# A change to a kernel

A Trainium2 kernel in raw Bass for eight cores. Each change is traced through the code before it is run; then its result is given, and at the end why.

## The inputs

From the reference program:

~~~python
kernel_name = 'mk_seq_postln_d1_jaxref_2048_d12554'
def setup_inputs(seed: int = 0):
    np.random.seed(seed)
    _w = jnp.asarray
    def _L0_attn_setup():
        import jax, jax.numpy as jnp
        import numpy as np
        B, S, H = (4, 2048, 2048)
        key = jax.random.key(seed)
        k1, k2, k3 = jax.random.split(key, 3)
        xav_qkv = float(np.sqrt(6.0 / (H + 3 * H)))
        xav_out = float(np.sqrt(6.0 / (H + H)))
        return {'hidden_states': jax.random.normal(k1, (B, S, H), dtype=jnp.float32), 'w_qkv': jax.random.uniform(k2, (3 * H, H), minval=-xav_qkv, maxval=xav_qkv, dtype=jnp.float32), 'b_qkv': jnp.zeros((3 * H,), dtype=jnp.float32), 'w_out': jax.random.uniform(k3, (H, H), minval=-xav_out, maxval=xav_out, dtype=jnp.float32), 'b_out': jnp.zeros((H,), dtype=jnp.float32)}
    _L0_attn_in = _L0_attn_setup()
    def _L0_ffn_setup():
        import jax, jax.numpy as jnp
        import numpy as np
        BLOCK = 64
        def dequant4bit(q, scale):
            return (q.astype(jnp.float32) - 7.5) * jnp.repeat(scale, BLOCK, axis=1)
        key = jax.random.key(seed)
        ks = jax.random.split(key, 11)
        B, S, D, H, R = (4, 2048, 2048, 8192, 16)
        return {'x1': jax.random.normal(ks[0], (B, S, D), jnp.float32), 'w_up_q': jax.random.randint(ks[1], (H, D), 0, 16, dtype=jnp.int32), 'w_up_scale': jax.random.uniform(ks[2], (H, D // BLOCK), jnp.float32) * 0.02, 'b_up': jax.random.normal(ks[3], (H,), jnp.float32) * 0.01, 'w_up_lora_a': jax.random.normal(ks[4], (D, R), jnp.float32) * 0.02, 'w_up_lora_b': jax.random.normal(ks[5], (R, H), jnp.float32) * 0.02, 'w_down_q': jax.random.randint(ks[6], (D, H), 0, 16, dtype=jnp.int32), 'w_down_scale': jax.random.uniform(ks[7], (D, H // BLOCK), jnp.float32) * 0.02, 'b_down': jax.random.normal(ks[8], (D,), jnp.float32) * 0.01, 'w_down_lora_a': jax.random.normal(ks[9], (H, R), jnp.float32) * 0.02, 'w_down_lora_b': jax.random.normal(ks[10], (R, D), jnp.float32) * 0.02}
    _L0_ffn_in = _L0_ffn_setup()
    _d = {
        "L0_attn_hidden_states": _L0_attn_in["hidden_states"],
        "L0_attn_w_qkv": _L0_attn_in["w_qkv"],
        "L0_attn_b_qkv": _L0_attn_in["b_qkv"],
        "L0_attn_w_out": _L0_attn_in["w_out"],
        "L0_attn_b_out": _L0_attn_in["b_out"],
        "L0_ffn_w_up_q": _L0_ffn_in["w_up_q"],
        "L0_ffn_w_up_scale": _L0_ffn_in["w_up_scale"],
        "L0_ffn_b_up": _L0_ffn_in["b_up"],
        "L0_ffn_w_up_lora_a": _L0_ffn_in["w_up_lora_a"],
        "L0_ffn_w_up_lora_b": _L0_ffn_in["w_up_lora_b"],
        "L0_ffn_w_down_q": _L0_ffn_in["w_down_q"],
        "L0_ffn_w_down_scale": _L0_ffn_in["w_down_scale"],
        "L0_ffn_b_down": _L0_ffn_in["b_down"],
        "L0_ffn_w_down_lora_a": _L0_ffn_in["w_down_lora_a"],
        "L0_ffn_w_down_lora_b": _L0_ffn_in["w_down_lora_b"],
    }
    _x0 = _d["L0_attn_hidden_states"]
    _d["L0_attn_hidden_states"] = jax.random.normal(jax.random.fold_in(jax.random.key(seed), 1), (4, 2048, 2048), dtype=_x0.dtype)
    del _x0
    return _d
~~~

## The kernel

This version passes the check below. Parts that the changes do not touch are left out, as marked.

~~~python
import contextlib
import numpy as np
import concourse.bass as bass
import concourse.mybir as mybir
from concourse.bass_utils import run_bass_kernel_spmd
F32 = mybir.dt.float32
BF16 = mybir.dt.bfloat16
I8 = mybir.dt.int8
AF = mybir.ActivationFunctionType
ALU = mybir.AluOpType
AX = mybir.AxisListType
EPS = 1e-5
D, T, TO, FF, R = 2048, 2048, 1024, 8192, 16
DC = D // 128
NT = TO // 128
RSQH = float(1.0 / np.sqrt(D))
NGRP = 4
SCRATCH = 4096
def build_program():
    nc = bass.Bass("TRN2", target_bir_lowering=False, dynamic_dma_scratch_size=SCRATCH)
    dram = nc.dram_tensor
    xq = dram("xq", [4, 128, 4, TO], F32, kind="ExternalInput")
    xo = dram("xo", [4, 128, 4, TO], F32, kind="ExternalInput")
    xk = dram("xk", [8, 128, DC, 2, 128], F32, kind="ExternalInput")
    xr = dram("xr", [NT, 128, D], F32, kind="ExternalInput")
# ... lines 26 to 30 left out
    bo = dram("bo", [1, D], F32, kind="ExternalInput")
# ... lines 32 to 42 left out
    LIMIT = 224960
    ARENA = nc.bump_sbuf(LIMIT)[0]
    SIZES = {F32: 4, BF16: 2, I8: 1}
    A0, B0, C0, D0, L0 = 0, 65536, 131072, 163840, 196608
    def at(name, shape, dtype, off):
        cols = int(np.prod(shape[1:]))
        assert off % 32 == 0 and off + cols * SIZES[dtype] <= LIMIT, name
        return nc.alloc_sbuf_tensor_at(name, shape, dtype, offset=ARENA + off)
# ... lines 51 to 54 left out
    s_z = [at(f"s_z{i}", [128, D], F32, A0 + 8192 * i if i < 5 else B0 + 8192 * (i - 5)) for i in range(NT)]
# ... lines 56 to 79 left out
    s_w0 = at("s_w0", [128, 4, 512], F32, C0 + 16384)
    s_wq = at("s_wq", [128, 2, 4, 4, 512], BF16, D0)
    s_g = at("s_g", [128, DC, TO], BF16, D0)
    s_px = at("s_px", [128, DC, TO], BF16, D0)
    s_x1t = at("s_x1t", [128, NT, 4, DC, 32], BF16, D0)
    s_wd = [[at(f"s_wd{db}{hf}", [128, 8, 512], BF16, off) for hf, off in enumerate(offs)]
            for db, offs in enumerate(((A0 + 40960, A0 + 49152), (A0 + 57344, B0 + 57344),
                                       (D0, D0 + 8192), (D0 + 16384, D0 + 24576)))]
    s_ss = at("s_ss", [128, 2, 4, 8, 128], BF16, L0)
    s_u = at("s_u", [128, 2, 2, 512], F32, L0 + 16384)
    s_p = at("s_p", [128, 2, T], BF16, L0 + 16384)
    s_ca = [at("s_ca0", [128, 512], F32, L0 + 24576), at("s_ca1", [128, 512], F32, B0 + 32768)]
    s_bo = at("s_bo", [128, D], F32, L0 + 8192)
    s_wu = at("s_wu", [128, 4, DC, 128], BF16, L0)
    s_q8u = at("s_q8u", [128, 2, DC, 128], I8, L0 + 16384)
    s_su = at("s_su", [128, 2, 128], F32, L0 + 20480)
    s_adn = at("s_adn", [128, 64, 32], BF16, L0 + 21504)
    M0 = L0 + 26624
    s_bqkv = at("s_bqkv", [128, 3 * DC], F32, M0)
    s_bup = at("s_bup", [128, 64], F32, M0 + 192)
    s_one = at("s_one", [128, 1], F32, M0 + 448)
    s_eps = at("s_eps", [128, 1], F32, M0 + 480)
    s_c = at("s_c", [128, 16], F32, M0 + 512)
    s_mx = at("s_mx", [128, 2, 4], F32, M0 + 576)
    s_sm = at("s_sm", [128, 2, 4], F32, M0 + 608)
    s_m1 = at("s_m1", [128, 2, 8], F32, M0 + 640)
    s_bn = at("s_bn", [128, NT, 4, 6], F32, M0 + 704)
    s_mv = at("s_mv", [128, NT, 8], F32, M0 + 1472)
    def quads(ahead):
        out = []
        for x in range(0, 8, 2):
            if x == 0 or x > ahead:
                for n in range(x, max(x + 2, ahead + 2) if x == 0 else x + 2):
                    out += [(n, 1), (n, 2)]
            out += [(x, 6), (x, 5), (x + 1, 6), (x + 1, 5), (x, 7), (x, 3), (x + 1, 7), (x + 1, 3), (x, 4), (x + 1, 4)]
        return out
    G, PX, CT = 0, 1, 2
    orders = [quads(0), quads(2), quads(0)]
    done = [{k: 56 * s + n + 1 for n, k in enumerate(orders[s])} for s in range(3)]
    pt_c = s_pt[:, :, :, :, :].rearrange("p n a c j -> p c (n a) j")
    tp_c = [s_tp[:, k].rearrange("p n a c j -> p c (n a) j") for k in range(3)]
    x1_c = s_x1t[:, :, :, :, :].rearrange("p n a c j -> p c (n a) j")
    g_n = s_g[:, :, :].rearrange("p c (n q) -> p c n q", q=128)
    px_n = s_px[:, :, :].rearrange("p c (n q) -> p c n q", q=128)
    ct_n = s_ct[:, :, :, :].rearrange("p n c q -> p c n q")
    NDMA = 4
    with contextlib.ExitStack() as stack:
        en = stack.enter_context
        pb = [en(nc.psum_tensor(f"pb{i}", [128, 512], F32)) for i in range(8)]
        def S(name):
            return en(nc.semaphore(name))
        def SS(name, n):
            return [S(f"{name}{i}") for i in range(n)]
        d_bias, d_bup = S("d_bias"), S("d_bup")
        d_x0, d_xp = SS("d_x0_", 4), [None] + SS("d_xp", 3)
        d_w0, d_wq = SS("d_w0_", 4), [[None] + SS("d_wq0_", 3)] + [SS(f"d_wq{g}_", 4) for g in range(1, 4)]
        d_wkv, d_xo, d_xk = SS("d_wkv", 8), SS("d_xo", 4), SS("d_xk", 8)
        d_wo = SS("d_wo", 8)
        d_pt, d_xr, d_x1t = SS("d_pt", NDMA), SS("d_xr", NT), SS("d_x1t", NDMA)
        v_tp, v_pt, a_pt, v_tx, v_xc, a_xc, a_x1b = (S(n) for n in ("v_tp", "v_pt", "a_pt", "v_tx", "v_xc", "a_xc", "a_x1b"))
        d_bo, d_bd, d_adn, d_aup, d_bupl, d_bdnl = (S(n) for n in ("d_bo", "d_bd", "d_adn", "d_aup", "d_bupl", "d_bdnl"))
        v_nrm0, v_bns = S("v_nrm0"), S("v_bns")
        d_q8u, d_su = SS("d_q8u", 2), SS("d_su", 2)
        d_q8d, d_sd = SS("d_q8d", 3), SS("d_sd", 2)
        d_y = SS("d_y", 2)
        v_const, v_x0, a_w0 = S("v_const"), S("v_x0"), S("a_w0")
        p_q, a_q, v_q = S("p_q"), S("a_q"), S("v_q")
        v_cacc, p_c, v_c = S("v_cacc"), S("p_c"), S("v_c")
        p_st = S("p_st")
        a_p1, a_p6, a_p5, a_c21 = S("a_p1"), S("a_p6"), S("a_p5"), S("a_c21")
        v_c11, v_c22, v_c12 = S("v_c11"), S("v_c22"), S("v_c12")
        v_s1, v_s2, v_s3, v_s4, v_tt = S("v_s1"), S("v_s2"), S("v_s3"), S("v_s4"), S("v_tt")
        p_s, v_mx, v_sm, a_exp, v_nrm = S("p_s"), S("v_mx"), S("v_sm"), S("a_exp"), S("v_nrm")
        g_bo, p_o, v_z, v_bn, a_std, v_ln, v_x1b, a_x1 = (S(n) for n in ("g_bo", "p_o", "v_z", "v_bn", "a_std", "v_ln", "v_x1b", "a_x1"))
        p_t1, a_t1, v_wu, p_wu, p_up, a_up = (S(n) for n in ("p_t1", "a_t1", "v_wu", "p_wu", "p_up", "a_up"))
        v_bd, v_wd, p_t2, v_t2, p_dn, v_dn = (S(n) for n in ("v_bd", "v_wd", "p_t2", "v_t2", "p_dn", "v_dn"))
        v_bn2, a_std2, v_ln2, v_y, a_y = (S(n) for n in ("v_bn2", "a_std2", "v_ln2", "v_y", "a_y"))
        LAST = NGRP - 1
        def last_order():
            out = [(i, db) for i in range(4) for db in (0, 1)]
            out += [(i, db) for i in range(4) for db in (2, 3)]
            return out + [(i, db) for i in range(4, NT) for db in range(4)]
        def wait_pt(e, tiles):
            for n in tiles:
                if n < NDMA:
                    e.wait_ge(d_pt[n], 256)
                else:
                    e.wait_ge(v_pt, 8 * (n - NDMA + 1))
                    e.wait_ge(a_pt, 8 * (n - NDMA + 1))
        def wait_x1(e, tiles):
            for n in tiles:
                if n < NDMA:
                    e.wait_ge(d_x1t[n], 256)
                else:
                    e.wait_ge(v_xc, 8 * (n - NDMA + 1))
                    e.wait_ge(a_xc, 8 * (n - NDMA + 1))
        def gpsimd_prog(e):
            e.wait_ge(d_w0[0], 16)
            for n in range(1, 4):
                e.dma_start(s_wq[:, 0, n, :, :], wq[0, n, :, :, :]).then_inc(d_wq[0][n], 16)
            for g in range(1, 4):
                e.dma_start(s_xq[:, 4 * g:4 * g + 4, :], xq[g, :, :, :]).then_inc(d_xp[g], 16)
                for n in range(4):
                    if g >= 2:
                        e.wait_ge(p_q, 32 * (g - 2) + 8 * (n + 1))
                    e.dma_start(s_wq[:, g % 2, n, :, :], wq[g, n, :, :, :]).then_inc(d_wq[g][n], 16)
            for j in range(4):
                e.dma_start(s_wk[j][:, :, :, :], wk[j, :, :, :, :]).then_inc(d_wkv[j], 16)
            e.wait_ge(v_q, 96)
            for j in range(4, 8):
                e.dma_start(s_wk[j][:, :, :, :], wk[j, :, :, :, :]).then_inc(d_wkv[j], 16)
            for j in range(4):
                e.wait_ge(p_st, done[G][(j // 2 * 2 + 1, 4)])
                e.wait_ge(v_s4, j // 2 * 2 + 2)
                e.dma_start(s_xo[:, 4 * j:4 * j + 4, :], xo[j, :, :, :]).then_inc(d_xo[j], 16)
            e.wait_ge(p_st, 56)
            for j in range(4):
                e.dma_start(s_xk[j][:, :, :, :], xk[j, :, :, :, :]).then_inc(d_xk[j], 16)
            e.wait_ge(p_s, 32)
            for j in range(5, 8):
                e.dma_start(s_xk[j][:, :, :, :], xk[j, :, :, :, :]).then_inc(d_xk[j], 16)
            wait_pt(e, range(NT))
            e.dma_start(s_xk[4][:, :, :, :], xk[4, :, :, :, :]).then_inc(d_xk[4], 16)
            for j in range(4):
                e.dma_start(s_wv[j][:, :, :, :], wv[j, :, :, :, :]).then_inc(d_wkv[j], 16)
            e.wait_ge(p_st, 112)
            for j in (0, 1, 2, 3, 4):
                e.dma_start(s_wo0[:, 2 * j:2 * j + 2, :], wo[j, :, :, :]).then_inc(d_wo[j], 16)
            for j in (4, 5):
                e.wait_ge(p_st, done[CT][(1, 4)])
                e.dma_start(s_wv[j - 4][:, :, :, :], wv[j, :, :, :, :]).then_inc(d_wkv[j], 16)
            for j in (5, 6):
                e.dma_start(s_wo1[:, 2 * j - 10:2 * j - 8, :], wo[j, :, :, :]).then_inc(d_wo[j], 16)
            for j in (6, 7):
                e.wait_ge(p_st, done[CT][(3, 4)])
                e.dma_start(s_wv[j - 4][:, :, :, :], wv[j, :, :, :, :]).then_inc(d_wkv[j], 16)
            e.dma_start(s_wo1[:, 4:6, :], wo[7, :, :, :]).then_inc(d_wo[7], 16)
            e.wait_ge(p_st, 168)
            e.wait_ge(d_bo, 16)
            e.dma_start(s_adn[:, :, :], adn[:, :, :]).then_inc(d_adn, 16)
            for i in range(NT):
                e.wait_ge(d_xr[i], 16)
                e.tensor_add(s_z[i][:, :], s_z[i][:, :], s_bo[:, :]).then_inc(g_bo, 1)
            wait_x1(e, range(0, 2))
            e.dma_start(s_aup[:, :, :], aup[:, :, :]).then_inc(d_aup, 16)
            wait_x1(e, range(2, 6))
            e.dma_start(s_bdnl[:, :], bdnl[:, :]).then_inc(d_bdnl, 16)
            wait_x1(e, range(6, NT))
            e.dma_start(s_bupl[:, :, :], bupl[:, :, :]).then_inc(d_bupl, 16)
        def load_up(e, u):
            if u >= 2:
                e.wait_ge(v_wu, u - 1)
            e.dma_start(s_q8u[:, u % 2, :, :], upq[u, :, :].rearrange("p (c m) -> p c m", m=128)).then_inc(d_q8u[u % 2], 16)
            e.dma_start(s_su[:, u % 2, :], ups[u, :, :]).then_inc(d_su[u % 2], 16)
        def load_dn(e, n):
# ... lines 235 to 244 left out
                e.wait_ge(v_wd, n - 2)
            e.dma_start(s_q8d[:, n % 3, :, :], dnq[g, db, hf, :, :].rearrange("p (c m) -> p c m", m=512)).then_inc(d_q8d[n % 3], 16)
        def sync_prog(e):
            for c in range(4):
                e.dma_start(s_x0[:, c, :], xq[0, :, c, :]).then_inc(d_x0[c], 16)
            e.dma_start(s_bqkv[:, :], bqkv[:, :]).then_inc(d_bias, 16)
            e.dma_start(s_bup[:, :], bup[:, :]).then_inc(d_bup, 16)
            for n in range(NDMA):
                e.wait_ge(v_tp, n + 1)
                for a in range(4):
                    for m in range(4):
                        e.dma_start(s_pt[32 * m:32 * m + 32, n, a], s_pu[32 * a:32 * a + 32, n % 2, m]).then_inc(d_pt[n], 16)
            for i in (4, 0, 1):
                if i == 4:
                    e.wait_ge(p_s, 32)
                else:
                    e.wait_ge(p_st, done[CT][(5, 4)])
                e.dma_start(s_z[i][:, :], xr[i, :, :]).then_inc(d_xr[i], 16)
            e.wait_ge(p_st, done[CT][(7, 3)])
            e.wait_ge(v_c12, 24)
            e.wait_ge(v_c22, 24)
            e.dma_start(s_bo[:, :], bo[0:1, :].to_broadcast([128, D])).then_inc(d_bo, 16)
            e.wait_ge(p_st, 168)
            for i in (2, 3, 5, 6, 7):
                e.dma_start(s_z[i][:, :], xr[i, :, :]).then_inc(d_xr[i], 16)
            load_up(e, 0)
            load_up(e, 1)
            load_up(e, 2)
            load_up(e, 3)
            for i in range(NDMA):
                e.wait_ge(v_tx, i + 1)
                for a in range(4):
                    for m in range(4):
                        e.dma_start(s_x1t[32 * m:32 * m + 32, i, a], s_xu[i][32 * a:32 * a + 32, m]).then_inc(d_x1t[i], 16)
            wait_x1(e, range(2, 4))
            e.dma_start(s_bd[:, :], bd[0:1, :].to_broadcast([128, D])).then_inc(d_bd, 16)
            n = 0
            for g in range(NGRP):
                for q in range(4):
                    k = (0, 1, 1, 2)[q] if g == 0 else 1
                    for _ in range(k):
                        load_dn(e, n)
                        n += 1
                    if 4 * g + q + 1 < 16:
# ... lines 289 to 293 left out
            for m, i in enumerate(range(NT)):
                e.wait_ge(v_y, i + 1)
                e.dma_start(y[i * 128:i * 128 + 128, 0:1024], s_z[i][:, 0:1024]).then_inc(d_y[0], 16)
                e.wait_ge(a_y, i + 1)
                e.dma_start(y[i * 128:i * 128 + 128, 1024:2048], s_z[i][:, 1024:2048]).then_inc(d_y[1], 16)
            e.wait_ge(d_y[0], 16 * NT)
            e.wait_ge(d_y[1], 16 * NT)
        def quads_pe(e, s, w, d_w, act, tt):
            half = (slice(0, 16), slice(16, 32)) if s == PX else (slice(0, 512), slice(512, 1024))
            for x, p in orders[s]:
# ... lines 304 to 306 left out
                if p == 1:
                    e.wait_ge(d_w[x], 32 if s == CT else 16)
                    if x >= 4:
                        e.wait_ge(a_c21, k - 3)
# ... lines 311 to 318 left out
                elif p == 2:
                    if x >= 4:
                        e.wait_ge(v_c12, k - 3)
                    elif s == G:
                        e.wait_ge(v_q, 96 - 3 + x)
                    elif s == PX:
                        e.wait_ge(a_exp, 29 + x)
                    else:
                        e.wait_ge(v_c12, 8 + 5 + x)
                        e.wait_ge(a_c21, 16)
                    out, lhs, rhs = cb, wx[:, 8:16, 0, :], act[:, 8:16, half[0]]
# ... lines 330 to 348 left out
                else:
                    e.wait_ge(v_c22, k + 1)
                    if x == 0:
                        e.wait_ge(v_tt, (4, 20, 28)[s])
                    out, lhs, rhs = a, wx[:, 8:16, 1, :], tt[3]
                for c in range(8):
# ... lines 355 to 360 left out
                    mm = e.matmul(out[:, :], lhs[:, c, :], rhs[:, c], start=(c == 0 and p in (1, 2, 5)),
                                  stop=(c == 7), skip_group_check=True)
                mm.then_inc(p_st, 1)
        def tensor_prog(e):
            for c in range(4):
# ... lines 366 to 390 left out
            for n in range(NT):
                if n == 1:
                    e.wait_ge(v_cacc, 2 * DC)
                    e.wait_ge(v_const, 2)
                    e.wait_ge(v_c12, 8)
                    for i in range(NT):
                        mm = e.matmul(pb[7][:, i:i + 1], s_ca[i // 4][:, i % 4 * 128:i % 4 * 128 + 128], s_one[:, 0:1],
                                      start=True, stop=True)
                    mm.then_inc(p_c, 1)
                for kb in range(4):
                    k = 4 * n + kb
                    if k < 8:
                        if k < 4:
                            e.wait_ge(a_c21, 5 + k)
                        else:
                            e.wait_ge(v_c12, 1 + k)
                        if k == 7:
                            e.wait_ge(v_c, 2)
                    else:
                        e.wait_ge(a_exp, k - 7)
                    for c in range(DC):
# ... lines 412 to 417 left out
                        if n == 4 and kb == 0 and c == 0:
                            e.wait_ge(v_c12, 8)
                            e.wait_ge(v_c22, 8)
                        s_x = s_xq if kb < 2 else s_xo
                        mm = e.matmul(pb[k % 8][:, :], s_g[:, c, n * 128:n * 128 + 128],
# ... lines 423 to 449 left out
            for g in range(NGRP):
                for Q in range(4 * g, 4 * g + 4):
                    for b in range(2):
# ... lines 453 to 455 left out
                        for j in range(4):
# ... lines 457 to 459 left out
                            if Q == 0:
                                e.wait_ge(v_z, 24 + bank + 1)
                                if b == 1 and j < 2:
                                    e.wait_ge(a_t1, j + 1)
# ... lines 464 to 472 left out
                        if k == 0:
                            e.wait_ge(d_aup, 16)
                            for bb in range(2):
                                e.wait_ge(v_z, 28 + bb + 1)
                                if bb == 1:
                                    wait_x1(e, range(4, NT))
# ... lines 479 to 482 left out
                                mm.then_inc(p_t1, 1)
                            e.wait_ge(d_bupl, 16)
                            e.wait_ge(a_t1, 1)
                        for j in range(4):
# ... lines 487 to 489 left out
                def low_rank_in():
                    e.wait_ge(a_up, 32 * g + 32)
                    for b in range(2):
                        for s in range(4):
                            for j in range(4):
                                c = 4 * s + j
                                mm = e.matmul(pb[6 + b][32 * j:32 * j + 32, :], s_adn[:, 16 * g + c, :],
                                              s_x2[:, c, b * 512:b * 512 + 512], start=(s == 0), stop=(s == 3),
                                              tile_position=(0, 32 * j))
                        mm.then_inc(p_t2, 1)
                order = last_order() if g == LAST else [(i, db) for db in range(4) for i in range(NT)]
                for n, (i, db) in enumerate(order):
# ... lines 502 to 519 left out
                    if n == 2:
                        e.wait_ge(d_bdnl, 16)
                        e.wait_ge(v_t2, 2 * NGRP)
                    for m in range(3) if n == 2 else range(n, n + 1 if n > 2 else n):
# ... lines 524 to 526 left out
        def quads_act(e, s, dest):
            if s == CT:
                e.wait_ge(d_bias, 16)
            for x, p in orders[s]:
# ... lines 531 to 533 left out
                if p in (2, 3, 7):
                    continue
                e.wait_ge(p_st, done[s][(x, p)])
                if p == 1:
                    if s == PX and x < 2:
# ... lines 539 to 541 left out
                    if x >= 2 and not (s == PX and x < 4):
                        e.wait_ge(v_c22, k - 1)
                    if s > 0 and x < 2 and s != PX:
                        e.wait_ge(v_c22, k - 1)
                    sem, out, src, row = a_p1, u15, a, x
                elif p == 6:
                    if x >= 2 or s == CT:
                        e.wait_ge(v_c12, k - 1)
                    sem, out, src, row = a_p6, u2, a, x
                elif p == 5:
                    e.wait_ge(v_c11, k + 3 if s == PX and x < 2 else k + 1)
                    sem, out, src, row = a_p5, u15, cb, 8 + x
                else:
# ... lines 555 to 561 left out
        def copy_p(e, n):
            e.wait_ge(v_tp, n + 1)
            for a in range(2, 4):
                for m in range(4):
                    e.activation(s_pt[32 * m:32 * m + 32, n, a], s_pu[32 * a:32 * a + 32, n % 2, m], AF.Copy).then_inc(a_pt, 1)
        def copy_x1(e, n):
            e.wait_ge(v_tx, n + 1)
            for a in range(2, 4):
                for m in range(4):
                    e.activation(s_x1t[32 * m:32 * m + 32, n, a], s_xu[n][32 * a:32 * a + 32, m], AF.Copy).then_inc(a_xc, 1)
        def scalar_prog(e):
            for c in range(4):
# ... lines 574 to 577 left out
            for t in range(32):
                e.wait_ge(p_q, t + 1)
                e.activation(s_qacc[:, t, :], pb[t % 8][:, :], AF.Copy).then_inc(a_q, 1)
            quads_act(e, G, g_n)
            for n in range(NT):
# ... lines 583 to 587 left out
                p_v = s_p[:, n % 2, :].rearrange("p (m c i) -> p c m i", m=4, i=32)
                for kb in range(4):
                    e.activation(p_v[:, 4 * kb:4 * kb + 4], pb[(4 * n + kb) % 8][:, :].rearrange("p (c m i) -> p c m i", m=4, i=32), AF.Exp,
                                 bias=s_m1[:, n % 2, 2:3], scale=RSQH,
                                 accum_out=s_sm[:, n % 2, kb:kb + 1]).then_inc(a_exp, 1)
            copy_p(e, NT - 1)
            quads_act(e, PX, px_n)
            quads_act(e, CT, ct_n)
            e.wait_ge(v_const, 2)
            for i in range(NT):
                e.wait_ge(v_bn, 5 * i + 5)
                e.activation(s_mv[:, i, 2:3], s_mv[:, i, 1:2], AF.Sqrt, bias=s_eps[:, 0:1]).then_inc(a_std, 1)
                if i < NT - 1:
                    e.wait_ge(v_ln, 2 * i + 2)
                    e.activation(s_x1b[:, i, :].rearrange("p (m c k) -> p c m k", m=4, k=32),
                                 s_z[i][:, :].rearrange("p (c m k) -> p c m k", m=4, k=32), AF.Identity,
                                 bias=s_mv[:, i, 4:5], scale=s_mv[:, i, 3:4]).then_inc(a_x1b, 1)
                    e.wait_ge(a_x1b, i + 1)
                else:
                    e.wait_ge(v_x1b, 1)
                if i >= NDMA:
                    copy_x1(e, i)
                e.activation(s_z[i][:, :], s_z[i][:, :], AF.Identity, bias=s_mv[:, i, 4:5],
                             scale=s_mv[:, i, 3:4]).then_inc(a_x1, 1)
            e.wait_ge(d_bup, 16)
            for b in range(2):
                e.wait_ge(p_t1, b + 1)
                e.activation(s_t1[:, b * 512:b * 512 + 512], pb[4 + b][:, :], AF.Copy).then_inc(a_t1, 1)
            for g in range(NGRP):
                for Q in range(4 * g, 4 * g + 4):
                    for b in range(2):
                        k = 2 * Q + b
                        for j in range(4):
# ... lines 621 to 626 left out
            for i in range(NT):
                e.wait_ge(v_bn2, 5 * i + 5)
                e.activation(s_mv[:, i, 2:3], s_mv[:, i, 1:2], AF.Sqrt, bias=s_eps[:, 0:1]).then_inc(a_std2, 1)
                e.wait_ge(v_ln2, 2 * i + 2)
                e.activation(s_z[i][:, 1024:2048], s_z[i][:, 1024:2048], AF.Identity, bias=s_mv[:, i, 4:5],
                             scale=s_mv[:, i, 3:4]).then_inc(a_y, 1)
        def sums_w(e, s, x0, w, d_w):
            k = 8 * s + x0
            if x0 > 0:
                e.wait_ge(p_st, done[s][(x0 - 1, 3)])
            elif s > 0:
                e.wait_ge(p_st, done[s - 1][(7, 3)])
            for x in (x0, x0 + 1):
                wx, ss = w[x % len(w)], s_ss[:, x % 2]
                e.wait_ge(d_w[x], 32 if s == CT else 16)
                e.tensor_add(ss[:, 0], wx[:, 0:8, 1, :], wx[:, 8:16, 1, :]).then_inc(v_s1, 1)
                e.wait_ge(v_s1, 8 * s + x + 1)
                e.tensor_sub(ss[:, 1], ss[:, 0], wx[:, 0:8, 0, :]).then_inc(v_s2, 1)
            for x in (x0, x0 + 1):
                wx, ss = w[x % len(w)], s_ss[:, x % 2]
                e.tensor_sub(ss[:, 2], wx[:, 0:8, 0, :], wx[:, 0:8, 1, :]).then_inc(v_s3, 1)
            for x in (x0, x0 + 1):
                wx, ss = w[x % len(w)], s_ss[:, x % 2]
                e.wait_ge(v_s2, 8 * s + x + 1)
                e.tensor_sub(ss[:, 3], wx[:, 8:16, 0, :], ss[:, 1]).then_inc(v_s4, 1)
        def sums_t(e, k, act, c0, c1, t1, t2, t3):
            lo, hi = slice(0, 512), slice(512, 1024)
            e.tensor_sub(t3[:, c0:c1], act[:, 8 + c0:8 + c1, hi], act[:, c0:c1, hi]).then_inc(v_tt, 1)
            e.wait_ge(v_tt, k + 1)
            e.tensor_add(t2[:, c0:c1], t3[:, c0:c1], act[:, c0:c1, lo]).then_inc(v_tt, 1)
            e.tensor_sub(t1[:, c0:c1], act[:, c0:c1, hi], act[:, c0:c1, lo]).then_inc(v_tt, 1)
        def sum_t4(e, k, act, c0, c1, t2, t4):
            e.wait_ge(v_tt, k + 2)
            e.tensor_sub(t4[:, c0:c1], act[:, 8 + c0:8 + c1, 0:512], t2[:, c0:c1]).then_inc(v_tt, 1)
# ... lines 661 to 673 left out
        def sums_px(e, k, c0, c1):
            e.wait_ge(a_c21, 8 + c1)
            e.wait_ge(v_c12, 8 + c1)
            e.wait_ge(v_c22, 8 + c1)
            sums_t(e, k, s_px, c0, c1, s_px[:, 0:8, 512:1024], s_tx[:, 0], s_tx[:, 1])
            sum_t4(e, k, s_px, c0, c1, s_tx[:, 0], s_tx[:, 2])
        def quads_dve(e, s, dest, w, d_w):
            for x, p in orders[s]:
                a, cb = (pb[n + x % 4][:, :].rearrange("p (n q) -> p n q", q=128) for n in (0, 4))
                u15, u2 = (s_u[:, x % 2, h, :].rearrange("p (n q) -> p n q", q=128) for h in range(2))
                k = 8 * s + x
                if p == 2:
                    e.wait_ge(p_st, done[s][(x, 2)])
                    e.wait_ge(a_p1, k + 1)
                    e.tensor_add(dest[:, x, 0:4], cb, u15).then_inc(v_c11, 1)
                    if s == G and x == 1:
                        sum_t4(e, 0, s_q, 0, 8, s_tq[:, 1], s_tq[:, 3])
                    if s == G and x in (2, 3, 6, 7):
                        bk_rows(e, x // 4, 8 * (x % 2))
                    if s == PX and x == 7:
                        sums_px(e, 20, 0, 6)
                elif p == 7:
                    e.wait_ge(p_st, done[s][(x, 7)])
                    e.wait_ge(a_p5, k + 1)
                    e.tensor_add(dest[:, 8 + x, 4:8], a, u15).then_inc(v_c22, 1)
                elif p == 3:
                    e.wait_ge(p_st, done[s][(x, 3)])
                    e.wait_ge(a_p6, k + 1)
                    e.tensor_add(dest[:, x, 4:8], cb, u2).then_inc(v_c12, 1)
                    if x % 2 == 1 and x < 7:
                        sums_w(e, s, x + 1, w, d_w)
        def bk_rows(e, b, m0):
            ca = s_ca[b]
            for m in range(m0, m0 + 8):
                q = s_q[:, m, b * 512:b * 512 + 512]
                if m == 0:
                    if b == 1:
                        e.wait_ge(p_st, done[G][(5, 4)])
                    e.tensor_scalar_mul(ca[:, :], q, s_bqkv[:, DC:DC + 1]).then_inc(v_cacc, 1)
                else:
                    e.wait_ge(v_cacc, DC * b + m)
                    e.scalar_tensor_tensor(ca[:, :], q, s_bqkv[:, DC + m:DC + m + 1], ca[:, :],
                                           ALU.mult, ALU.add).then_inc(v_cacc, 1)
        def vector_prog(e):
# ... lines 718 to 722 left out
            for n in range(32, 128):
# ... lines 724 to 729 left out
                if n < 96:
                    e.tensor_add(s_qacc[:, t, :], pb[t % 8][:, :], s_qacc[:, t, :]).then_inc(v_q, 1)
                else:
                    if n == 96:
# ... lines 734 to 742 left out
            for n in range(NT):
                h = n % 2
                for kb in range(4):
                    e.wait_ge(p_s, 4 * n + kb + 1)
                    e.reduce_max(s_mx[:, h, kb:kb + 1], pb[(4 * n + kb) % 8][:, :], AX.X).then_inc(v_mx, 1)
                if n == 0:
                    e.wait_ge(p_c, 1)
                    e.tensor_copy(s_c[:, 0:8], pb[7][:, 0:8]).then_inc(v_c, 1)
                    e.wait_ge(v_c, 1)
                    e.tensor_scalar_mul(s_c[:, 8:16], s_c[:, 0:8], RSQH).then_inc(v_c, 1)
# ... lines 753 to 774 left out
                if n >= NDMA:
                    e.wait_ge(v_tp, n + 1)
                    for a in range(2):
                        for m in range(4):
                            e.tensor_copy(s_pt[32 * m:32 * m + 32, n, a], s_pu[32 * a:32 * a + 32, h, m]).then_inc(v_pt, 1)
                if n == 3:
                    sums_w(e, PX, 0, s_xk, d_xk)
            sums_p(e, NT - 1)
            quads_dve(e, PX, px_n, s_xk, d_xk)
            sums_w(e, CT, 0, s_wv, d_wkv)
            sums_px(e, 24, 6, 8)
            quads_dve(e, CT, ct_n, s_wv, d_wkv)
            def deq_up(u):
                e.wait_ge(d_q8u[u % 2], 16 * (u // 2 + 1))
                e.wait_ge(d_su[u % 2], 16 * (u // 2 + 1))
                if u < 2:
                    e.wait_ge(p_st, 168)
                elif u < 4:
                    e.wait_ge(g_bo, NT)
                else:
                    e.wait_ge(p_wu, u - 3)
                e.scalar_tensor_tensor(s_wu[:, u % 4, :, :], s_q8u[:, u % 2, :, :], 7.5,
                                       s_su[:, u % 2:u % 2 + 1, :].to_broadcast([128, DC, 128]),
                                       ALU.subtract, ALU.mult).then_inc(v_wu, 1)
            def deq_dn(n):
                g, db, hf = n // 8, (n // 2) % 4, n % 2
                s = n // 2
                e.wait_ge(d_q8d[n % 3], 16 * (n // 3 + 1))
                e.wait_ge(d_sd[s % 2], 16 * (s // 2 + 1))
                if g == LAST and db >= 2:
                    e.wait_ge(p_up, 128)
                elif s >= 2:
                    e.wait_ge(p_dn, 8 * (s - 1))
                else:
                    e.wait_ge(p_o, 32)
                s_w = s_wd[db if g == LAST else db % 2]
                e.scalar_tensor_tensor(s_w[hf][:, :, :], s_q8d[:, n % 3, :, :], 7.5,
                                       s_sd[:, s % 2:s % 2 + 1, :].to_broadcast([128, 8, 512]),
                                       ALU.subtract, ALU.mult).then_inc(v_wd, 1)
            def turn_x1(i):
                if i < NT - 1:
                    e.wait_ge(a_x1b, i + 1)
                else:
                    e.wait_ge(v_x1b, 1)
                    wait_x1(e, range(0, 1))
                e.transpose(s_xu[i][:, :, :, :].rearrange("p m c j -> p (m c j)"), s_x1b[:, i, :]).then_inc(v_tx, 1)
                if i >= NDMA:
                    e.wait_ge(v_tx, i + 1)
                    for a in range(2):
                        for m in range(4):
                            e.tensor_copy(s_x1t[32 * m:32 * m + 32, i, a], s_xu[i][32 * a:32 * a + 32, m]).then_inc(v_xc, 1)
            deq_up(0)
            deq_up(1)
            for i in range(NT):
                for j in range(4):
                    if i > 0 and j == 2:
                        turn_x1(i - 1)
                    if i in (4, 5) and j == 0:
                        deq_up(i - 2)
                    t = 4 * i + j
                    e.wait_ge(p_o, t + 1)
                    e.wait_ge(g_bo, i + 1)
                    e.tensor_add(s_z[i][:, j * 512:j * 512 + 512], pb[t % 8][:, :],
                                 s_z[i][:, j * 512:j * 512 + 512]).then_inc(v_z, 1)
                    e.wait_ge(v_z, t + 1)
                    e.bn_stats(s_bn[:, i, j, :], s_z[i][:, j * 512:j * 512 + 512]).then_inc(v_bn, 1)
                e.wait_ge(v_bn, 5 * i + 4)
                e.bn_aggr(s_mv[:, i, 0:2], s_bn[:, i, :, :].rearrange("p a b -> p (a b)")).then_inc(v_bn, 1)
                e.wait_ge(a_std, i + 1)
                e.reciprocal(s_mv[:, i, 3:4], s_mv[:, i, 2:3]).then_inc(v_ln, 1)
                e.wait_ge(v_ln, 2 * i + 1)
                e.tensor_scalar(s_mv[:, i, 4:5], s_mv[:, i, 0:1], s_mv[:, i, 3:4], -1.0,
                                ALU.mult, ALU.mult).then_inc(v_ln, 1)
            e.wait_ge(v_ln, 2 * NT)
            e.tensor_scalar(s_x1b[:, NT - 1, :].rearrange("p (m c k) -> p c m k", m=4, k=32),
                            s_z[NT - 1][:, :].rearrange("p (c m k) -> p c m k", m=4, k=32),
                            s_mv[:, NT - 1, 0:1], s_mv[:, NT - 1, 3:4], ALU.subtract, ALU.mult).then_inc(v_x1b, 1)
            turn_x1(NT - 1)
            def add_z(g, n, i, db):
                e.wait_ge(p_dn, 32 * g + n + 1)
                if g == 0:
                    e.wait_ge(v_bd, i + 1)
                else:
                    e.wait_ge(v_dn, 32 * g)
                z = s_z[i][:, db * 512:db * 512 + 512]
                e.tensor_add(z, pb[n % 8][:, :], z).then_inc(v_dn, 1)
            def low_rank_acc(g):
                for b in range(2):
                    e.wait_ge(p_t2, 2 * g + b + 1)
                    t2a = s_t2a[:, b * 512:b * 512 + 512]
                    if g == 0:
                        e.tensor_copy(t2a, pb[6 + b][:, :]).then_inc(v_t2, 1)
                    elif g < LAST:
                        e.wait_ge(v_t2, 2 * g)
                        e.tensor_add(t2a, pb[6 + b][:, :], t2a).then_inc(v_t2, 1)
                    else:
                        e.wait_ge(v_t2, 2 * g)
                        e.tensor_add(s_t2[:, b * 512:b * 512 + 512], pb[6 + b][:, :], t2a).then_inc(v_t2, 1)
            n = 0
            for g in range(NGRP):
                for q in range(4):
                    if g == 0 and q == 0:
                        e.wait_ge(d_bd, 16)
                        for i in range(NT):
                            e.wait_ge(a_x1, i + 1)
                            e.tensor_add(s_z[i][:, :], s_z[i][:, :], s_bd[:, :]).then_inc(v_bd, 1)
                    k = (0, 1, 1, 2)[q] if g == 0 else 1
                    for _ in range(k):
# ... lines 883 to 897 left out
                else:
# ... lines 899 to 901 left out
                    for m, (i, db) in enumerate(last_order()):
# ... lines 903 to 907 left out
                        e.wait_ge(v_dn, 32 * g + m + 1)
                        e.bn_stats(s_bn[:, i, db, :], s_z[i][:, db * 512:db * 512 + 512]).then_inc(v_bns, 1)
                        if db == 3:
                            e.wait_ge(v_bns, m + 1)
                            e.bn_aggr(s_mv[:, i, 0:2],
                                      s_bn[:, i, :, :].rearrange("p a b -> p (a b)")).then_inc(v_bn2, 5)
                            e.wait_ge(a_std2, i + 1)
                            e.reciprocal(s_mv[:, i, 3:4], s_mv[:, i, 2:3]).then_inc(v_ln2, 1)
                            e.wait_ge(v_ln2, 2 * i + 1)
                            e.tensor_scalar(s_mv[:, i, 4:5], s_mv[:, i, 0:1], s_mv[:, i, 3:4], -1.0,
# ... lines 918 to 928 left out
def own_first(a, half):
    return a if half == 0 else np.concatenate([a[TO:], a[:TO]], axis=0)
def panels(w):
    return np.ascontiguousarray(w.reshape(DC, 128, 2, 8, 128).transpose(3, 1, 0, 2, 4))
def core_inputs(x_b, half):
    c = np.ascontiguousarray
    xp = own_first(x_b, half)
    xT = xp.T.reshape(4, 4, 128, T)
    return {
        "xq": c(xT[:, :, :, :TO].transpose(0, 2, 1, 3)),
        "xo": c(xT[:, :, :, TO:].transpose(0, 2, 1, 3)),
        "xk": panels(xp),
        "xr": c(xp[:TO].reshape(NT, 128, 128, DC).transpose(0, 1, 3, 2).reshape(NT, 128, D)),
    }
# ... lines 943 to 946 left out
    def f(a):
        return np.asarray(a, dtype=f32)
    def feats(a):
        return a.reshape(a.shape[:-1] + (128, DC)).swapaxes(-1, -2).reshape(a.shape)
# ... lines 951 to 989 left out
def kernel(L0_attn_hidden_states, L0_attn_w_qkv, L0_attn_b_qkv, L0_attn_w_out,
# ... lines 991 to 995 left out
    B = x.shape[0]
# ... lines 997 to 1016 left out
~~~

## The check

Each version is built for the chip and then run in the instruction-level simulator with its race detector on. The run must end, and the outputs must be finite and agree with the reference within bounds. A version can fail by a data race, a semaphore race, a deadlock, NaN or inf, wrong values, a read of memory that it has not written, or a refusal by the build. The simulator fills memory that was never written with NaN and refuses most reads of bytes that still belong to an earlier tile. The race detector takes semaphore waits and drains, with what follows from them, as order. Queue order serves between TensorE's matmuls and transposes, except in the row-tile case below; on another engine it does not order a compute instruction's write after an earlier compute instruction's read, whatever the distance. It also counts as data races, when nothing orders them, two engines on one PSUM bank and 32-partition quadrant, reads included; two matmuls from different row tiles of one tiling mode into one bank and quadrant; and two Pool instructions in which different Q7 cores both read or both write the same 16 partitions, the cores being counted from each operand's start partition. A wait on an engine's compute instruction covers its earlier compute instructions. Most reads of SBUF or PSUM bytes last written under another tensor's name are refused, padding included.

## Change 1, to the kernel above

~~~diff
--- before.py
+++ after.py
@@ -89,7 +89,7 @@
     s_u = at("s_u", [128, 2, 2, 512], F32, L0 + 16384)
     s_p = at("s_p", [128, 2, T], BF16, L0 + 16384)
     s_ca = [at("s_ca0", [128, 512], F32, L0 + 24576), at("s_ca1", [128, 512], F32, B0 + 32768)]
-    s_bo = at("s_bo", [128, D], F32, L0 + 8192)
+    s_bo = [at("s_bo0", [128, D], F32, A0 + 32768), at("s_bo1", [128, D], F32, D0 + 16384)]
     s_wu = at("s_wu", [128, 4, DC, 128], BF16, L0)
     s_q8u = at("s_q8u", [128, 2, DC, 128], I8, L0 + 16384)
     s_su = at("s_su", [128, 2, 128], F32, L0 + 20480)
@@ -122,7 +122,7 @@
     g_n = s_g[:, :, :].rearrange("p c (n q) -> p c n q", q=128)
     px_n = s_px[:, :, :].rearrange("p c (n q) -> p c n q", q=128)
     ct_n = s_ct[:, :, :, :].rearrange("p n c q -> p c n q")
-    NDMA = 4
+    NDMA, NDX = 4, 5
     with contextlib.ExitStack() as stack:
         en = stack.enter_context
         pb = [en(nc.psum_tensor(f"pb{i}", [128, 512], F32)) for i in range(8)]
@@ -135,9 +135,10 @@
         d_w0, d_wq = SS("d_w0_", 4), [[None] + SS("d_wq0_", 3)] + [SS(f"d_wq{g}_", 4) for g in range(1, 4)]
         d_wkv, d_xo, d_xk = SS("d_wkv", 8), SS("d_xo", 4), SS("d_xk", 8)
         d_wo = SS("d_wo", 8)
-        d_pt, d_xr, d_x1t = SS("d_pt", NDMA), SS("d_xr", NT), SS("d_x1t", NDMA)
+        d_pt, d_xr, d_x1t = SS("d_pt", NDMA), SS("d_xr", NT), SS("d_x1t", NDX)
         v_tp, v_pt, a_pt, v_tx, v_xc, a_xc, a_x1b = (S(n) for n in ("v_tp", "v_pt", "a_pt", "v_tx", "v_xc", "a_xc", "a_x1b"))
-        d_bo, d_bd, d_adn, d_aup, d_bupl, d_bdnl = (S(n) for n in ("d_bo", "d_bd", "d_adn", "d_aup", "d_bupl", "d_bdnl"))
+        d_bo = SS("d_bo", 2)
+        d_bd, d_adn, d_aup, d_bupl, d_bdnl = (S(n) for n in ("d_bd", "d_adn", "d_aup", "d_bupl", "d_bdnl"))
         v_nrm0, v_bns = S("v_nrm0"), S("v_bns")
         d_q8u, d_su = SS("d_q8u", 2), SS("d_su", 2)
         d_q8d, d_sd = SS("d_q8d", 3), SS("d_sd", 2)
@@ -150,7 +151,7 @@
         v_c11, v_c22, v_c12 = S("v_c11"), S("v_c22"), S("v_c12")
         v_s1, v_s2, v_s3, v_s4, v_tt = S("v_s1"), S("v_s2"), S("v_s3"), S("v_s4"), S("v_tt")
         p_s, v_mx, v_sm, a_exp, v_nrm = S("p_s"), S("v_mx"), S("v_sm"), S("a_exp"), S("v_nrm")
-        g_bo, p_o, v_z, v_bn, a_std, v_ln, v_x1b, a_x1 = (S(n) for n in ("g_bo", "p_o", "v_z", "v_bn", "a_std", "v_ln", "v_x1b", "a_x1"))
+        v_bo, p_o, v_z, v_bn, a_std, v_ln, v_x1b, a_x1 = (S(n) for n in ("v_bo", "p_o", "v_z", "v_bn", "a_std", "v_ln", "v_x1b", "a_x1"))
         p_t1, a_t1, v_wu, p_wu, p_up, a_up = (S(n) for n in ("p_t1", "a_t1", "v_wu", "p_wu", "p_up", "a_up"))
         v_bd, v_wd, p_t2, v_t2, p_dn, v_dn = (S(n) for n in ("v_bd", "v_wd", "p_t2", "v_t2", "p_dn", "v_dn"))
         v_bn2, a_std2, v_ln2, v_y, a_y = (S(n) for n in ("v_bn2", "a_std2", "v_ln2", "v_y", "a_y"))
@@ -168,11 +169,11 @@
                     e.wait_ge(a_pt, 8 * (n - NDMA + 1))
         def wait_x1(e, tiles):
             for n in tiles:
-                if n < NDMA:
+                if n < NDX:
                     e.wait_ge(d_x1t[n], 256)
                 else:
-                    e.wait_ge(v_xc, 8 * (n - NDMA + 1))
-                    e.wait_ge(a_xc, 8 * (n - NDMA + 1))
+                    e.wait_ge(v_xc, 8 * (n - NDX + 1))
+                    e.wait_ge(a_xc, 8 * (n - NDX + 1))
         def gpsimd_prog(e):
             e.wait_ge(d_w0[0], 16)
             for n in range(1, 4):
@@ -215,11 +216,9 @@
                 e.dma_start(s_wv[j - 4][:, :, :, :], wv[j, :, :, :, :]).then_inc(d_wkv[j], 16)
             e.dma_start(s_wo1[:, 4:6, :], wo[7, :, :, :]).then_inc(d_wo[7], 16)
             e.wait_ge(p_st, 168)
-            e.wait_ge(d_bo, 16)
+            e.wait_ge(v_c12, 24)
+            e.wait_ge(v_c22, 24)
             e.dma_start(s_adn[:, :, :], adn[:, :, :]).then_inc(d_adn, 16)
-            for i in range(NT):
-                e.wait_ge(d_xr[i], 16)
-                e.tensor_add(s_z[i][:, :], s_z[i][:, :], s_bo[:, :]).then_inc(g_bo, 1)
             wait_x1(e, range(0, 2))
             e.dma_start(s_aup[:, :, :], aup[:, :, :]).then_inc(d_aup, 16)
             wait_x1(e, range(2, 6))
@@ -254,25 +253,27 @@
                 for a in range(4):
                     for m in range(4):
                         e.dma_start(s_pt[32 * m:32 * m + 32, n, a], s_pu[32 * a:32 * a + 32, n % 2, m]).then_inc(d_pt[n], 16)
-            for i in (4, 0, 1):
-                if i == 4:
-                    e.wait_ge(p_s, 32)
-                else:
-                    e.wait_ge(p_st, done[CT][(5, 4)])
+            e.wait_ge(p_s, 32)
+            e.dma_start(s_bo[0][:, :], bo[0:1, :].to_broadcast([128, D])).then_inc(d_bo[0], 16)
+            e.wait_ge(p_st, done[CT][(5, 4)])
+            for i in (0, 1):
                 e.dma_start(s_z[i][:, :], xr[i, :, :]).then_inc(d_xr[i], 16)
-            e.wait_ge(p_st, done[CT][(7, 3)])
+            e.wait_ge(p_st, 168)
             e.wait_ge(v_c12, 24)
             e.wait_ge(v_c22, 24)
-            e.dma_start(s_bo[:, :], bo[0:1, :].to_broadcast([128, D])).then_inc(d_bo, 16)
-            e.wait_ge(p_st, 168)
-            for i in (2, 3, 5, 6, 7):
-                e.dma_start(s_z[i][:, :], xr[i, :, :]).then_inc(d_xr[i], 16)
             load_up(e, 0)
             load_up(e, 1)
+            e.dma_start(s_bo[1][:, :], bo[0:1, :].to_broadcast([128, D])).then_inc(d_bo[1], 16)
+            for i in (2, 3, 4, 5, 6, 7):
+                if i == 4:
+                    e.wait_ge(v_bo, 2)
+                e.dma_start(s_z[i][:, :], xr[i, :, :]).then_inc(d_xr[i], 16)
             load_up(e, 2)
             load_up(e, 3)
-            for i in range(NDMA):
+            for i in range(NDX):
                 e.wait_ge(v_tx, i + 1)
+                if i == 4:
+                    e.wait_ge(v_bo, NT)
                 for a in range(4):
                     for m in range(4):
                         e.dma_start(s_x1t[32 * m:32 * m + 32, i, a], s_xu[i][32 * a:32 * a + 32, m]).then_inc(d_x1t[i], 16)
@@ -597,6 +598,8 @@
             for i in range(NT):
                 e.wait_ge(v_bn, 5 * i + 5)
                 e.activation(s_mv[:, i, 2:3], s_mv[:, i, 1:2], AF.Sqrt, bias=s_eps[:, 0:1]).then_inc(a_std, 1)
+                if i > NDX:
+                    copy_x1(e, i - 1)
                 if i < NT - 1:
                     e.wait_ge(v_ln, 2 * i + 2)
                     e.activation(s_x1b[:, i, :].rearrange("p (m c k) -> p c m k", m=4, k=32),
@@ -605,7 +608,6 @@
                     e.wait_ge(a_x1b, i + 1)
                 else:
                     e.wait_ge(v_x1b, 1)
-                if i >= NDMA:
                     copy_x1(e, i)
                 e.activation(s_z[i][:, :], s_z[i][:, :], AF.Identity, bias=s_mv[:, i, 4:5],
                              scale=s_mv[:, i, 3:4]).then_inc(a_x1, 1)
@@ -784,13 +786,17 @@
             sums_w(e, CT, 0, s_wv, d_wkv)
             sums_px(e, 24, 6, 8)
             quads_dve(e, CT, ct_n, s_wv, d_wkv)
+            def add_bo(i):
+                e.wait_ge(d_bo[i > 1], 16)
+                e.wait_ge(d_xr[i], 16)
+                e.tensor_add(s_z[i][:, :], s_z[i][:, :], s_bo[i > 1][:, :]).then_inc(v_bo, 1)
+            add_bo(0)
+            add_bo(1)
             def deq_up(u):
                 e.wait_ge(d_q8u[u % 2], 16 * (u // 2 + 1))
                 e.wait_ge(d_su[u % 2], 16 * (u // 2 + 1))
-                if u < 2:
+                if u < 4:
                     e.wait_ge(p_st, 168)
-                elif u < 4:
-                    e.wait_ge(g_bo, NT)
                 else:
                     e.wait_ge(p_wu, u - 3)
                 e.scalar_tensor_tensor(s_wu[:, u % 4, :, :], s_q8u[:, u % 2, :, :], 7.5,
@@ -818,33 +824,41 @@
                     e.wait_ge(v_x1b, 1)
                     wait_x1(e, range(0, 1))
                 e.transpose(s_xu[i][:, :, :, :].rearrange("p m c j -> p (m c j)"), s_x1b[:, i, :]).then_inc(v_tx, 1)
-                if i >= NDMA:
+                if i >= NDX:
                     e.wait_ge(v_tx, i + 1)
                     for a in range(2):
                         for m in range(4):
                             e.tensor_copy(s_x1t[32 * m:32 * m + 32, i, a], s_xu[i][32 * a:32 * a + 32, m]).then_inc(v_xc, 1)
-            deq_up(0)
-            deq_up(1)
-            for i in range(NT):
-                for j in range(4):
-                    if i > 0 and j == 2:
-                        turn_x1(i - 1)
-                    if i in (4, 5) and j == 0:
-                        deq_up(i - 2)
-                    t = 4 * i + j
-                    e.wait_ge(p_o, t + 1)
-                    e.wait_ge(g_bo, i + 1)
-                    e.tensor_add(s_z[i][:, j * 512:j * 512 + 512], pb[t % 8][:, :],
-                                 s_z[i][:, j * 512:j * 512 + 512]).then_inc(v_z, 1)
-                    e.wait_ge(v_z, t + 1)
-                    e.bn_stats(s_bn[:, i, j, :], s_z[i][:, j * 512:j * 512 + 512]).then_inc(v_bn, 1)
-                e.wait_ge(v_bn, 5 * i + 4)
-                e.bn_aggr(s_mv[:, i, 0:2], s_bn[:, i, :, :].rearrange("p a b -> p (a b)")).then_inc(v_bn, 1)
+            def norm_x1(i):
                 e.wait_ge(a_std, i + 1)
                 e.reciprocal(s_mv[:, i, 3:4], s_mv[:, i, 2:3]).then_inc(v_ln, 1)
                 e.wait_ge(v_ln, 2 * i + 1)
                 e.tensor_scalar(s_mv[:, i, 4:5], s_mv[:, i, 0:1], s_mv[:, i, 3:4], -1.0,
                                 ALU.mult, ALU.mult).then_inc(v_ln, 1)
+            deq_up(0)
+            deq_up(1)
+            for i in range(NT):
+                for j in range(4):
+                    t = 4 * i + j
+                    e.wait_ge(p_o, t + 1)
+                    e.wait_ge(v_bo, i + 1)
+                    e.tensor_add(s_z[i][:, j * 512:j * 512 + 512], pb[t % 8][:, :],
+                                 s_z[i][:, j * 512:j * 512 + 512]).then_inc(v_z, 1)
+                    if j == 0 and i > 0:
+                        norm_x1(i - 1)
+                    e.wait_ge(v_z, t + 1)
+                    e.bn_stats(s_bn[:, i, j, :], s_z[i][:, j * 512:j * 512 + 512]).then_inc(v_bn, 1)
+                e.wait_ge(v_bn, 5 * i + 4)
+                e.bn_aggr(s_mv[:, i, 0:2], s_bn[:, i, :, :].rearrange("p a b -> p (a b)")).then_inc(v_bn, 1)
+                if i > 0:
+                    turn_x1(i - 1)
+                if i < 4:
+                    add_bo(i + 2)
+                if i in (1, 2):
+                    deq_up(i + 1)
+                if i in (3, 4):
+                    add_bo(i + 3)
+            norm_x1(NT - 1)
             e.wait_ge(v_ln, 2 * NT)
             e.tensor_scalar(s_x1b[:, NT - 1, :].rearrange("p (m c k) -> p c m k", m=4, k=32),
                             s_z[NT - 1][:, :].rearrange("p (c m k) -> p c m k", m=4, k=32),
~~~

### Trace

1. Hunks in order.
- `s_bo` becomes two tensors, at A0+32768 and D0+16384; L0+8192 is vacated.
- `NDX = 5` is added beside `NDMA = 4`.
- `d_x1t` grows to 5 semaphores and `d_bo` to 2; `g_bo` becomes `v_bo`.
- `wait_x1` splits at NDX.
- gpsimd loses the bias adds and `d_bo`/`d_xr` waits, and gains `v_c12`/`v_c22` waits.
- sync reorders the loads of bo, z and up weights, and runs five x1t DMA rounds.
- scalar delays `copy_x1`.
- vector gains `add_bo`; `deq_up(2)`/`deq_up(3)` wait on `p_st` in place of `g_bo`; `turn_x1` and the new `norm_x1` move inside the loop.

2. Bytes of `s_bo0`. It is 2048*4 = 8192 bytes, A0+32768..40960. `s_z[4]` lies at A0+8192*4 = A0+32768, exactly the same bytes. The old code loaded z4 there after `p_s >= 32`, and the bo0 DMA now issues after the same wait, so earlier tenants are gone as before. Does z4 overwrite the bias too soon? z4 is loaded after `if i == 4: e.wait_ge(v_bo, 2)`, and increments 1 and 2 are `add_bo(0)` and `add_bo(1)`, the only readers of `s_bo[0]`. Those adds waited on `d_bo[0] >= 16`, so the two DMA writes are ordered too, and z4 is read under its own name after `d_xr[4]`.

3. Bytes of `s_bo1`: D0+16384..24576. Earlier tenant `s_px` (D0..D0+32768) is read by TensorE in the CT pass and by vector in `sums_px(e, 24, 6, 8)`. The DMA issues after `p_st >= 168`, `v_c12 >= 24` and `v_c22 >= 24`. The first covers TensorE; the others are on vector instructions later than `sums_px`. Scalar's px writes precede the TensorE work that consumed them.

4. Later tenant: `s_x1t` is 4*16*32*2 = 4096 bytes per tile, so tiles 4 and 5 sit exactly on `s_bo1`; tiles 0 to 3 end at D0+16384. Order of `add_bo`: 0, 1 before the loop; i=0 gives 2, i=1 gives 3, i=2 gives 4, i=3 gives 5 and 6, i=4 gives 7. `v_bo` reaches 8 at the end of trip 4. Tile 4 is written by sync DMAs after `e.wait_ge(v_bo, NT)`, so all bias reads are done.

5. Tile 5 is written by vector `tensor_copy` and scalar `copy_x1(5)` with no explicit `v_bo >= 8`. Is the same-engine write after the read by `add_bo(7)` ordered? Trip 6 waits only `v_bo >= 7`. However, trip 5 waits `v_z >= 21`, an increment of a vector instruction issued after `add_bo(7)`, and a wait on an instruction covers earlier ones. `e.wait_ge(v_tx, 6)` directly before the copy does the same. Scalar waits the same `v_tx >= 6`.

6. gpsimd. Removed with the adds: `d_bo >= 16` and the eight `d_xr` waits. `s_adn` covers L0+21504..25600, over the end of `s_u` and part of `s_ca0`. The old `d_bo` carried `v_c12`/`v_c22` at 24; both are now direct waits, so vector reads of `s_u` are done. `s_ca0` was read by TensorE long before `p_st` 168. The aup, bdnl and bupl loads retain tile waits. For `range(2, 6)`, tile 4 is `d_x1t[4] >= 256` and tile 5 is `v_xc`/`a_xc >= 8`: the same tiles.

7. Counts. Tile 4's DMA is 4*4 = 16 transfers of 16, giving 256. Tiles 5, 6 and 7 give `v_xc` 8, 16, 24 from `if i >= NDX`. Scalar copies: i=6 runs `copy_x1(5)`, i=7 runs `copy_x1(6)` by `if i > NDX`, then the `else` branch runs `copy_x1(7)`. `a_xc` also ends at 24. The retained `copy_x1(e, i)` line has the indentation of `e.wait_ge(v_x1b, 1)`, so it belongs to the `else`; nothing is copied twice.

8. Deadlock between vector and scalar? Trip i=1: j=0 adds, then `norm_x1(0)` waits `a_std >= 1`, whose Sqrt waits `v_bn >= 5`, reached at the end of trip 0. `v_ln` reaches 2, scalar writes x1b(0), and `turn_x1(0)` at the end of trip 1 gets `a_x1b >= 1`. Trip 6: scalar waits `v_bn >= 35`, gives `a_std` 7, and then `copy_x1(5)` waits `v_tx >= 6`. `turn_x1(5)` follows that `bn_aggr` and needs `a_x1b >= 6` from scalar trip 5; no cycle.

9. Last trip: `norm_x1(6)` at i=7, j=0 needs `a_std` 7, already given before `copy_x1(5)`. Scalar then makes x1b(6); `turn_x1(6)` runs at the end of trip 7. Scalar trip 7 gives `a_std` 8 at `v_bn >= 40` before `copy_x1(6)`. `norm_x1(7)` then gives `v_ln` 16, `v_x1b`, and the turn of tile 7. Scalar's final copy gets `v_tx` 8.

10. sync. `load_up(0)` and `load_up(1)` have no `v_wu` wait. `v_bo >= 2` needs bo0, z0 and z1, all issued earlier. `load_up(2)` and `load_up(3)` need `v_wu` 1 and 2, from `deq_up(0)` and `deq_up(1)`, which precede the loop. All z loads precede the x1t rounds, so `add_bo(7)` never depends on a blocked queue. Round 4 waits `v_tx >= 5` (end of trip 5) and `v_bo >= 8` (end of trip 4).

11. `deq_up(2)` and `deq_up(3)` now write L0+8192..16384 in trips 1 and 2. The old wait on `g_bo` protected `s_bo`, which no longer lives there. `s_ss` (16384 bytes from L0) is the other tenant: its TensorE reads end by `p_st` 168, and TensorE had waited on vector's sums. Load 3 arrives without anything from the x1t rounds.

12. Arithmetic. z = xr + bo, then projection added after `v_bo >= i + 1`; adds are in order 0..7, so that count names `add_bo(i)`. The statistics wait `v_z` and `v_bn` as before; `norm_x1(i)` reads `s_mv[:, i]` after the Sqrt. Vector takes two SBUF fp32 inputs starting at partition 0, which is legal and in one quadrant. `s_bo[i > 1]` indexes the list by a bool: 0 for z0 and z1, else 1.

13. `s_xu[4]` is now read by DMA, later than the former engine copies. Could a later tenant overwrite it first? Addresses in lines 56 to 79 are left out. Visible gates: bdnl waits tile 4 through `range(2, 6)`; TensorE waits `wait_x1(e, range(4, NT))` before the second `p_t1`, and scalar's up phase follows both `p_t1`. The waits of `load_dn` and lines 883 to 897 are partly left out, but `deq_up(4)` waits `p_wu >= 1`. Nothing printed shows an overwrite.

14. Remaining: new semaphores add two to roughly 150, below the 256 on the core, of which some are reserved. No new PSUM access; the projection banks are still released by `v_z`, whose increment precedes `norm_x1` in trip j=0.

15. Weighing: no fault follows from the printed lines. The riskiest new access is tile 5 of `s_x1t` over `s_bo1`, closed by `e.wait_ge(v_tx, i + 1)`; tile 4 is closed by `e.wait_ge(v_bo, NT)`. What remains is a race on `s_xu[4]` through hidden addresses, possible but unsupported. The forecast is a pass.

Verdict before the run: it passes the check (chance of passing: 82 in 100).

### Result

The version passed the check. It also gave the right result on a Trainium2 chip.

## Why change 1 passed

A near version failed with a semaphore race:

~~~text
SemaphoreRace: SP (I-337) increments semaphore 180:d_bo from 16 to 32 and is not ordered after DVE (I-10164)'s wait for it >= 16, which can be met by SP (I-326) (incremented it to 16) and also by this update: on hardware the wait may pass after either.
~~~

From that version to this one:

~~~diff
--- before.py
+++ after.py
@@ -138,5 +138,6 @@
         d_pt, d_xr, d_x1t = SS("d_pt", NDMA), SS("d_xr", NT), SS("d_x1t", NDX)
         v_tp, v_pt, a_pt, v_tx, v_xc, a_xc, a_x1b = (S(n) for n in ("v_tp", "v_pt", "a_pt", "v_tx", "v_xc", "a_xc", "a_x1b"))
-        d_bo, d_bd, d_adn, d_aup, d_bupl, d_bdnl = (S(n) for n in ("d_bo", "d_bd", "d_adn", "d_aup", "d_bupl", "d_bdnl"))
+        d_bo = SS("d_bo", 2)
+        d_bd, d_adn, d_aup, d_bupl, d_bdnl = (S(n) for n in ("d_bd", "d_adn", "d_aup", "d_bupl", "d_bdnl"))
         v_nrm0, v_bns = S("v_nrm0"), S("v_bns")
         d_q8u, d_su = SS("d_q8u", 2), SS("d_su", 2)
@@ -254,5 +255,5 @@
                         e.dma_start(s_pt[32 * m:32 * m + 32, n, a], s_pu[32 * a:32 * a + 32, n % 2, m]).then_inc(d_pt[n], 16)
             e.wait_ge(p_s, 32)
-            e.dma_start(s_bo[0][:, :], bo[0:1, :].to_broadcast([128, D])).then_inc(d_bo, 16)
+            e.dma_start(s_bo[0][:, :], bo[0:1, :].to_broadcast([128, D])).then_inc(d_bo[0], 16)
             e.wait_ge(p_st, done[CT][(5, 4)])
             for i in (0, 1):
@@ -263,5 +264,5 @@
             load_up(e, 0)
             load_up(e, 1)
-            e.dma_start(s_bo[1][:, :], bo[0:1, :].to_broadcast([128, D])).then_inc(d_bo, 16)
+            e.dma_start(s_bo[1][:, :], bo[0:1, :].to_broadcast([128, D])).then_inc(d_bo[1], 16)
             for i in (2, 3, 4, 5, 6, 7):
                 if i == 4:
@@ -787,5 +788,5 @@
             quads_dve(e, CT, ct_n, s_wv, d_wkv)
             def add_bo(i):
-                e.wait_ge(d_bo, 16 if i < 2 else 32)
+                e.wait_ge(d_bo[i > 1], 16)
                 e.wait_ge(d_xr[i], 16)
                 e.tensor_add(s_z[i][:, :], s_z[i][:, :], s_bo[i > 1][:, :]).then_inc(v_bo, 1)
~~~

The easiest place to break was the bias semaphore. The bias is now loaded by two SP DMAs: `s_bo[0]` after `p_s >= 32`, and `s_bo[1]` after `p_st >= 168`, `v_c12 >= 24` and `v_c22 >= 24`. Nothing printed makes SP wait for the Vector engine's first bias wait before the second DMA goes out: `e.wait_ge(v_bo, 2)` comes only later, before `s_z[4]`.

The near version counted both on one `d_bo`. Its first adds waited for 16, which the message says SP (I-326) can meet, and also SP (I-337), the update from 16 to 32. The differing lines make these the two bias loads and the DVE wait that of `add_bo` for tile 0 or 1; the message does not say which tile.

`d_bo = SS("d_bo", 2)` and `e.wait_ge(d_bo[i > 1], 16)` leave each semaphore one DMA, so 16 has one meaning. The checker's rule comes from the message. The Trainium skill's DMA page gives the chip side: two DMAs in flight on one semaphore can fill a count before the earlier one has landed, so each in-flight slot gets its own. The near version on a chip: not run. In the kernel before the change, `d_bo` had a single DMA, so no second increment existed.

The trace in hindsight. The forecast was right. Step 2 came nearest to the deciding point with "Those adds waited on `d_bo[0] >= 16`", but no step asked what a shared counter would do; step 1 only lists "`d_bo` to 2". Step 1's "move inside the loop" is to be read as moving within it: `turn_x1` was already called in the loop, at `j == 2`, and the work of `norm_x1` already stood at the end of each trip. The recounts agree: 4096 bytes per `s_x1t` tile, `v_bo` at 8 after trip 4, `v_z >= 21` in trip 5, `a_xc` at 24, 150 semaphores before and 152 after. Step 13 rested on the left-out `s_xu` addresses, and the earlier-tenant claims of steps 2 and 3 rest partly on left-out lines. The pass shows no race on `s_xu[4]` in the simulator.

To carry over. When one DMA load is split into two on the same queue, check whether both increment one semaphore while an intermediate count is waited on; unless the second is issued only after that wait has passed, or only after the first load's increment has been waited for, give each its own semaphore.
